# A change to a kernel

A Trainium2 kernel in raw Bass. Each change is traced through the code before it is run; then its result is given, and at the end why.

## The inputs

From the reference program:

~~~python
kernel_name = 'mk_adj_preln_d1_adj_r2_ddd8a1'
~~~

The reference program's inputs, by name, type and shape:

~~~text
x: float32 [64, 128, 128]
adj: float32 [64, 128, 128]
L0_gnn_w_se: float32 [3, 128]
L0_gnn_b_se: float32 [3]
L0_gnn_conv1_w: float32 [128, 128, 1]
L0_gnn_bn1_g: float32 [128]
L0_gnn_bn1_b: float32 [128]
L0_gnn_bn1_m: float32 [128]
L0_gnn_bn1_v: float32 [128]
L0_gnn_conv2_w: float32 [128, 128, 17]
L0_gnn_bn2_g: float32 [128]
L0_gnn_bn2_b: float32 [128]
L0_gnn_bn2_m: float32 [128]
L0_gnn_bn2_v: float32 [128]
L0_gnn_w_msg: float32 [128, 128]
L0_gnn_b_msg: float32 [128]
L0_gnn_w_ih: float32 [384, 256]
L0_gnn_b_ih: float32 [384]
L0_gnn_w_hh: float32 [384, 128]
L0_gnn_b_hh: float32 [384]
~~~

## The kernel

This version passes the check below. Parts that the changes do not touch are left out, as marked.

~~~python
from contextlib import ExitStack
import concourse.bass as bass
from concourse import mybir
F32 = mybir.dt.float32
F32R = mybir.dt.float32r
BF16 = mybir.dt.bfloat16
ALU = mybir.AluOpType
ACT = mybir.ActivationFunctionType
AX = mybir.AxisListType
EPS = 1e-5
GB = 4
QUAD = 32
def gnn_block(nc, x, adj, w_se, b_se, conv1_w, bn1_g, bn1_b, bn1_m, bn1_v, conv2_w, bn2_g, bn2_b, bn2_m, bn2_v,
              w_msg, b_msg, w_ih, b_ih, w_hh, b_hh, out):
    NB, N, D = x.shape
    NSE = w_se.shape[0]
    TAPS = conv2_w.shape[2]
    PB = 2 * GB
    NP = NB // PB
    GC = GB * N
    PC = PB * N
    MS = D + NSE + 1
    VN = N // 4
# ... lines 24 to 27 left out
    ctx = ExitStack()
    with ctx:
        def sb(name, shape, dt=F32):
            return ctx.enter_context(nc.sbuf_tensor(name, shape, dt))
        def sem(name):
            return ctx.enter_context(nc.semaphore(name))
        NVEC = 8 + NSE
        edge_m = [sb(f"edge_m{k}", [N, GC]) for k in range(2)]
        c1_nat, msg_nat = (edge_m[0][:, k * D:(k + 1) * D] for k in range(2))
        vecs = edge_m[0][0:NVEC, 2 * D:3 * D]
        vcol = sb("vcol", [D, NVEC])
        bn_rstd = sb("bn_rstd", [D, 2])
        bn_scale = sb("bn_scale", [D, 2])
        bn_ms = sb("bn_ms", [D, 2])
        bn_shift = sb("bn_shift", [D, 2])
        bias_row = sb("bias_row", [N, MS])
# ... lines 44 to 49 stand in the diff
                    "a": (C0, -1, SHIFTS4, 0), "a0": (PHASE + 0, 0, SHIFTS5, 0), "a1": (PHASE + 2, 0, SHIFTS5, 1),
                    "b": (C1, -1, SHIFTS4, 0), "b0": (PHASE + 1, 0, SHIFTS5, 0), "b1": (PHASE + 3, 0, SHIFTS5, 1)}
        FIRST_MAT, CONV1, count = {}, 0, 1
        for name, (_, _, shifts, _) in PRODUCTS.items():
            FIRST_MAT[name] = count
            count += len(shifts)
        HH = count
        IH, NMAT = HH + 3, HH + 9
        CONV_MATS = HH
        w_hi = sb("w_hi", [D, NMAT, D], F32R)
        w_lo = sb("w_lo", [D, NMAT, D], F32R)
        w_ms = sb("w_ms", [D, MS])
        ident = sb("ident", [128, 128])
        ident_b = sb("ident_b", [128, 128], BF16)
        halves = sb("halves", [128, PB])
        GD_AT, TAPS_AT, NAT_AT = 0, 9 * D, (9 + TAPS) * D
# ... lines 66 to 86 left out
        t_rz = placed(2 * GC).rearrange("n (g c) -> n g c", c=2 * D)
        n_buf = placed(GC).rearrange("n (g d) -> n g d", d=D)
# ... lines 89 to 93 left out
        adj_T = [sb(f"adj_T{k}", [N, GC]) for k in range(2)]
# ... lines 95 to 112 left out
        ms_b = sb("ms_b", [N, PB, MS])
# ... lines 114 to 117 left out
        dist_l = sb("dist_l", [N, PB, QUAD], BF16)
        dist_r = sb("dist_r", [N, PB, QUAD], BF16)
        dist_lT = sb("dist_lT", [128, 2, GB, N], BF16)
        dist_rT = sb("dist_rT", [128, 2, N], BF16)
        nmp_hi, nmp_lo = ([sb(f"nmp_{part}{i}", [D, GC], F32R) for i in range(3)] for part in ("hi", "lo"))
        conv_hi = sb("conv_hi", [D, PC], F32R)
        conv_lo = sb("conv_lo", [D, PC], F32R)
        banks = [ctx.enter_context(nc.psum_tensor(f"banks{k}", [128, 2 * GC], F32)) for k in range(4)]
        bank = [banks[k // 2][:, k % 2 * GC:(k % 2 + 1) * GC] for k in range(8)]
        B_CA, B_CB, B_R, B_Z, B_HN, B_N, B_F0, B_F1 = range(8)
        B_F = (B_F0, B_F1)
        vecs_in, msgw_in, c1_in, c2_in, gruw_in, bias_in = (sem(n) for n in (
            "vecs_in", "msgw_in", "c1_in", "c2_in", "gruw_in", "bias_in"))
        bn1_in, vecs_in_pool = sem("bn1_in"), sem("vecs_in_pool")
        x_in = [[sem(f"x_in{i}_{k}") for k in range(2)] for i in range(4)]
        adj_in_sem = [sem(f"adj_in_sem{k}") for k in range(2)]
        out_done = [sem(f"out_done{k}") for k in range(2)]
        const_set, dve_const = sem("const_set"), sem("dve_const")
        vecT_done, vcol_ready, bn_rstd_ready, bn_chain = (sem(n) for n in (
            "vecT_done", "vcol_ready", "bn_rstd_ready", "bn_chain"))
        gate_bias_in, gate_bias_ready = sem("gate_bias_in"), sem("gate_bias_ready")
        tapT_done, taps_ready_dve, taps_ready = (sem(n) for n in ("tapT_done", "taps_ready_dve", "taps_ready"))
        comb_g, comb_gcopy, comb_f, comb_copy, comb_last, comb_d = (sem(n) for n in (
            "comb_g", "comb_gcopy", "comb_f", "comb_copy", "comb_last", "comb_d"))
        msgT_done, w_ms_ready = sem("msgT_done"), sem("w_ms_ready")
        wT_done, w_hi_ready, w_lo_ready = sem("wT_done"), sem("w_hi_ready"), sem("w_lo_ready")
        stats_ready, parts_ready, parts2_ready, mean_ready, vareps_ready, rstd_ready, nbias_ready, xnorm_ready = (sem(n) for n in (
            "stats_ready", "parts_ready", "parts2_ready", "mean_ready", "vareps_ready", "rstd_ready", "nbias_ready", "xnorm_ready"))
        hT_done, hf_ready, hhi_ready, hg_ready, hlo_ready = (sem(n) for n in (
            "hT_done", "hf_ready", "hhi_ready", "hg_ready", "hlo_ready"))
        conv1_done, a1f_ready, sums_ready, a1hi_ready, a1lo_ready = (sem(n) for n in (
            "conv1_done", "a1f_ready", "sums_ready", "a1hi_ready", "a1lo_ready"))
        msg_done, msb_ready, msg_ready = sem("msg_done"), sem("msb_ready"), sem("msg_ready")
        ssq_ready, emb_ready, part_ready, rest_ready, dist_in_ready = (sem(n) for n in (
            "ssq_ready", "emb_ready", "part_ready", "rest_ready", "dist_in_ready"))
        distT_done, dlT_ready, drT_ready, adjT_ready, dist_done = (sem(n) for n in (
            "distT_done", "dlT_ready", "drT_ready", "adjT_ready", "dist_done"))
        edge_ready, edgem_ready = sem("edge_ready"), sem("edgem_ready")
        nmp_done, nmphi_ready, nmplo_ready = sem("nmp_done"), sem("nmphi_ready"), sem("nmplo_ready")
        product_done = {n: sem(f"{n}_done") for n in ("g", "g1", "a", "a1", "b", "b1")}
# ... lines 158 to 165 stand in the diff
            if value > 0:
                eng.wait_ge(s, value)
        def half(k):
            return slice(k * GC, (k + 1) * GC)
        def x_count(s):
            return 64 * (s // 4 + 1)
        def x_rows(s, k):
            return x[s * PB + k * GB:s * PB + (k + 1) * GB].rearrange("b (v r) d -> r v b d", r=4)
        def y_rows(s, b):
            return out[s * PB + b].rearrange("(v r) d -> r v d", r=4)
        UNITS = [slice(0, 2), slice(2, 4), slice(4, 6), slice(6, 8)]
        LAST_UNITS = UNITS[:3] + [slice(6, 7), slice(7, 8)]
        def units(s):
            return LAST_UNITS if s == NP - 1 else UNITS
        def unit_count(s, u):
            return len(UNITS) * s + u + 1
        def before_unit(s, u):
            return unit_count(s, u - 2) if u < 4 else unit_count(s, 1)
        def slots(s, u):
            first = units(s)[u].start % GB
            return slice(first, first + units(s)[u].stop - units(s)[u].start)
        def gate_bank(s, b):
            if s == NP - 1 and b >= GB:
                return (B_F0, B_F1, B_R, B_Z)[b - GB]
            return (B_R, B_Z, B_HN, B_N)[b % GB]
        def gate_cols(s, u, first, last):
            graphs = units(s)[u]
            b = gate_bank(s, graphs.start)
            if graphs.stop - graphs.start == 1:
                return bank[b][:, first:last].unsqueeze(1)
            return banks[b // 2][:, :].rearrange("n (g c) -> n g c", g=2)[:, :, first:last]
# ... lines 197 to 200 left out
        def blocks(first, last):
            return slice((VOFF + first) * GB, (VOFF + last) * GB)
        def twice(ap):
            return ap.unsqueeze(1).broadcast_to([128, 2, VC])
        TAP_GROUPS = (slice(1, 14, 4), slice(3, 16, 4), slice(2, 15, 4), slice(0, 13, 4), slice(16, 17))
        TAP_BANKS = (B_HN, B_N, B_F0, B_F1, B_HN)
        GRU_PARTS = ((HH, B_N), (IH, B_HN), (IH + 3, B_F1))
        SPLITS = {"conv1": (CONV1, bank[B_N][:, 0:D].unsqueeze(1)),
# ... lines 209 to 214 left out
        for i, (mat, at) in enumerate(GRU_PARTS):
            SPLITS[f"gru{i}"] = (mat, bank[at][:, 0:3 * D].rearrange("p (m d) -> p m d", d=D))
# ... lines 217 to 223 left out
        MSG_PARTS = ((0, 3), (3, 6), (6, 8))
        def msg_banks(t):
            return ((B_CB, B_R, B_Z), (B_F1, B_CB, B_CA))[t] if t < 2 else (B_R, B_Z, B_HN)
        def conv1_bank(t, k):
            return bank[B_F[k]] if t else bank[(B_CA, B_CB)[k]]
        def nmp_bank(t, k):
            return bank[((B_HN, B_N), (B_CA, B_CB), B_F)[min(t, 2)][k]]
# ... lines 231 to 234 left out
        def _(sp):
# ... lines 236 to 239 left out
            def load_adj(s, k):
                src = adj[s * PB + k * GB:s * PB + (k + 1) * GB].rearrange("b (c r) m -> c b (r m)", r=4)
                for i in range(4):
                    sp.dma_start(adj_in[k][i * QUAD:(i + 1) * QUAD, :, 3 - i:3 - i + 4 * N], src
# ... lines 244 to 257 left out
            sp.dma_start(gate_bias[:, N_COL:N_COL + D], b_ih[2 * D:3 * D].partition_broadcast(N)).then_inc(gate_bias_in, 16)
            sp.dma_start(gate_bias[:, RZ_COL:HN_COL], b_ih[0:2 * D].partition_broadcast(N)).then_inc(gate_bias_in, 16)
            sp.dma_start(gate_bias[:, HN_COL:GC], b_hh[2 * D:3 * D].partition_broadcast(N)).then_inc(gate_bias_in, 16)
# ... lines 261 to 268 left out
            def iteration(s):
                if s + 2 < NP:
# ... lines 271 to 273 left out
                if s > 0:
                    for b in range(PB):
                        sp.wait_ge(y_ready, unit_count(s - 1, b // 2))
                        store_y(s - 1, b)
                if s > 0 and s + 3 < NP:
# ... lines 279 to 281 left out
            for s in range(NP):
                iteration(s)
            for b in (0, 1, 2, 3, 4, 6):
                sp.wait_ge(y_ready, unit_count(NP - 1, b // 2))
                store_y(NP - 1, b)
            sp.wait_ge(out_done[0], 64 * NP)
            sp.wait_ge(out_done[1], 64 * NP)
        @block.gpsimd
        def _(pool):
# ... lines 291 to 296 left out
            pool.tensor_copy(ident_b[:, :], ident[:, :]).then_inc(const_set, 1)
# ... lines 298 to 302 left out
                pool.tensor_tensor(rstd[t % 3][:, graphs], var_eps[:, graphs], halves[:, graphs], ALU.pow
                                   ).then_inc(rstd_ready, 1)
                pool.wait_ge(rstd_ready, i + 1)
                pool.wait_ge(mean_ready, i + 1)
                pool.tensor_tensor(norm_bias[t % 3][:, graphs], neg_mean[:, graphs], rstd[t % 3][:, graphs], ALU.mult
                                   ).then_inc(nbias_ready, 1)
            pool.dma_start(bias_row[:, 0:D], b_msg.partition_broadcast(N)).then_inc(bias_in, 16)
            pool.dma_start(bias_row[:, D:D + NSE], b_se.partition_broadcast(N)).then_inc(bias_in, 16)
            norm_rstd(0, 0, slice(0, GB))
            norm_rstd(1, 0, slice(GB, PB))
            for i in range(2):
                col = slice(i, i + 1)
                pool.wait_ge(vcol_ready, i + 1)
                pool.tensor_scalar(bn_rstd[:, col], vcol[:, 4 * i + 3:4 * i + 4], EPS, None, ALU.add
                                   ).then_inc(bn_rstd_ready, 1)
                pool.wait_ge(bn_rstd_ready, 2 * i + 1)
# ... lines 319 to 325 stand in the diff
        def _(act):
            for k in range(2):
                for r in range(2, 4):
                    act.dma_start(x_slots[0][r * VN:(r + 1) * VN, k * GB:(k + 1) * GB, :], x_rows(0, k)[r]
                                  ).then_inc(x_in[0][k], 16)
            for row, src in enumerate((bn1_g, bn1_b, bn1_m, bn1_v)):
                act.dma_start(vecs[row:row + 1, :], src.rearrange("(a d) -> a d", a=1)).then_inc(bn1_in, 16)
            act.dma_start(vecs[8:NVEC, :], w_se).then_inc(vecs_in, 16)
            for row, src in enumerate((bn2_g, bn2_b, bn2_m)):
                act.dma_start(vecs[4 + row:5 + row, :], src.rearrange("(a d) -> a d", a=1)).then_inc(vecs_in, 16)
            def weights_high(name):
                mat, src = SPLITS[name]
                if name in ("conv1", "gru0", "gru1", "gru2"):
                    act.wait_ge(wT_done, ("conv1", "gru0", "gru1", "gru2").index(name) + 1)
                elif name in ("g0", "g1"):
                    act.wait_ge(comb_g, 1 if name == "g0" else 2)
                elif name in ("a", "b"):
                    act.wait_ge(comb_f, "ab".index(name) + 1)
                elif name == "g":
# ... lines 345 to 347 left out
                act.activation(w_hi[:, mat:mat + src.shape[1], :], src, ACT.Copy).then_inc(w_hi_ready, 1)
            def taps_out(c):
                act.wait_ge(tapT_done, c + 1)
                group = taps[:, TAP_GROUPS[c], :]
                act.activation(group, bank[TAP_BANKS[c]][:, 0:group.shape[1] * D].rearrange("p (m d) -> p m d", d=D),
                               ACT.Copy).then_inc(taps_ready, 1)
# ... lines 354 to 360 left out
            def h_nodes(s, k):
# ... lines 362 to 364 left out
                if s > 0:
                    act.wait_ge(y_ready, unit_count(s - 1, 2 * k + 1))
# ... lines 367 to 369 left out
            def g_copies():
                act.wait_ge(taps_ready_dve, 2)
                act.activation(g_d[:, 4, :], taps[:, 1, :], ACT.Copy, scale=-1.0).then_inc(comb_gcopy, 1)
                act.activation(g_d[:, 8, :], taps[:, 15, :], ACT.Copy).then_inc(comb_gcopy, 1)
            def tap_copies():
                act.wait_ge(taps_ready, 3)
                act.activation(f_first[0][:, 0, :], taps[:, 0, :], ACT.Copy).then_inc(comb_copy, 1)
                act.activation(f_first[1][:, 8, :], taps[:, 16, :], ACT.Copy).then_inc(comb_copy, 1)
                act.activation(f_d[1][:, 4, :], taps[:, 16, :], ACT.Copy).then_inc(comb_copy, 1)
            def last_tap_copy():
                act.wait_ge(comb_f, 1)
                act.activation(f_d[0][:, 4, :], f_first[0][:, 8, :], ACT.Copy).then_inc(comb_last, 1)
# ... lines 382 to 384 left out
            def h_columns(t, k):
# ... lines 386 to 388 left out
                act.activation(h_f[p][:, half(k)], bank[B_F[k]][:, :], ACT.Relu).then_inc(hf_ready, 1)
                act.activation(h_hi[p][:, half(k)], bank[B_F[k]][:, :], ACT.Relu).then_inc(hhi_ready, 1)
            def h_by_graph(t, k):
                act.wait_ge(hT_done, 2 * t + k + 1)
                act.activation(h_g[k].rearrange("p (b n) -> p b n", b=GB), by_graph(bank[B_F[k]]), ACT.Relu
# ... lines 394 to 400 left out
            def a1_high_sums(t):
                wait(act, product_done["b1"], t)
                act.wait_ge(sums_ready, 4 * (t + 1))
                act.activation(a1_hi[:, 4:9, :, blocks(-1, VN)], a1_f[:, 4:9, :, blocks(-1, VN)], ACT.Copy
                               ).then_inc(a1hi_ready, 1)
            def a1_high_phases(t):
                act.wait_ge(a1f_ready, 2 * t + 2)
                wait(act, product_done["b1"], t)
                act.activation(a1_hi[:, 0:4, :, blocks(0, VN)], a1_f[:, 0:4, :, blocks(0, VN)], ACT.Copy
                               ).then_inc(a1hi_ready, 1)
            def message_relu(t):
                act.wait_ge(msb_ready, 3 * (t + 1))
                act.activation(ms_b[:, :, 0:D], ms_b[:, :, 0:D], ACT.Relu).then_inc(msg_ready, 1)
            def dist_sides_out(t):
                act.wait_ge(distT_done, t + 1)
                wait(act, dist_done, 2 * t)
                for q in range(GB):
                    rows = slice(q * QUAD, (q + 1) * QUAD)
                    act.activation(dist_lT[rows, :, q, :],
                                   bank[B_F0][rows, 0:N].bitcast(BF16).rearrange("p (k n) -> p k n", k=2), ACT.Copy
                                   ).then_inc(dlT_ready, 1)
                act.activation(dist_rT[:, :, :], bank[B_F1][:, 0:N].bitcast(BF16).rearrange("p (k n) -> p k n", k=2),
                               ACT.Copy).then_inc(drT_ready, 1)
            def edges(t, k):
                act.wait_ge(dist_done, 2 * t + k + 1)
                wait(act, nmp_done, 2 * (t - 1) + k + 1)
                act.activation(edge_m[k][:, :], bank[dist_banks(t)[k]][:, :], ACT.Exp).then_inc(edge_ready, 1)
            def nmp_high(t, k):
                act.wait_ge(nmp_done, 2 * t + k + 1)
                act.activation(nmp_hi[nmp_half(t, k)][:, :], nmp_bank(t, k)[:, :], ACT.Copy).then_inc(nmphi_ready, 1)
            def g_scaled(s):
                act.wait_ge(product_done["g"], s + 1)
                wait(act, t_ready, s)
                if s == 0:
                    act.wait_ge(bn_chain, 6)
                    act.wait_ge(w_lo_ready, splits_until("g1"))
                act.activation(g_s, bank[B_CA][:, 0:VC], ACT.Identity, bias=bn_shift[:, 1:2], scale=bn_scale[:, 1:2]
                               ).then_inc(gs_ready, 1)
# ... lines 439 to 466 stand in the diff
                act.activation(t_rz[:, slots(s, u), :], gate_cols(s, u, RZ_COL, HN_COL), ACT.Tanh, scale=0.5
                               ).then_inc(rz_ready, 1)
            def gate_n(s, u):
                act.wait_ge(npre_ready, unit_count(s, u))
                act.activation(n_buf[:, slots(s, u), :], n_buf[:, slots(s, u), :], ACT.Tanh).then_inc(ngate_ready, 1)
            def first_pair():
                weights_high("conv1")
                h_columns(0, 0)
                h_columns(0, 1)
                act.wait_ge(bn_chain, 3)
                conv1_out(0, 0)
                h_by_graph(0, 0)
                conv1_out(0, 1)
                h_by_graph(0, 1)
                weights_high("g")
                g_copies()
# ... lines 483 to 492 left out
                message_relu(0)
                g_scaled(0)
                dist_sides_out(0)
                weights_high("a0")
                weights_high("a1")
                weights_high("b")
                x_normed(1, 0)
                x_normed(1, 1)
                weights_high("b0")
                h_copies(1, 0)
                weights_high("b1")
                edges(0, 0)
                h_copies(1, 1)
                edges(0, 1)
                weights_high("gru0")
# ... lines 508 to 532 stand in the diff
                edges(1, 1)
                a1_high_sums(1)
                gates_rz(0, 2)
                x_normed(2, 0)
                gate_n(0, 2)
                nmp_high(1, 0)
                x_normed(2, 1)
                nmp_high(1, 1)
                gates_rz(0, 3)
                h_by_graph(2, 0)
                h_by_graph(2, 1)
                h_columns(2, 0)
                h_columns(2, 1)
                a1_high_phases(1)
            def iteration(s):
                t = s + 1
                ahead = t < NP
                if s > 1:
                    gates_rz(s - 1, 3)
                    if ahead:
                        h_copies(t, 0)
                        h_copies(t, 1)
                gate_n(s - 1, 3)
                g_scaled(s)
                if ahead:
                    conv1_out(t, 0)
                    conv1_out(t, 1)
                    message_relu(t)
# ... lines 561 to 571 stand in the diff
                conv_high(s, 1)
                if ahead:
                    a1_high_sums(t)
                    a1_high_phases(t)
                if s + 2 < NP:
# ... lines 577 to 590 stand in the diff
                if s + 2 < NP:
                    x_normed(s + 2, 1)
                gates_rz(s, 2)
                gate_n(s, 2)
            first_pair()
            for s in range(1, NP):
                iteration(s)
            for u in (3, 4):
                gates_rz(NP - 1, u)
            for u in (3, 4):
                gate_n(NP - 1, u)
            for b, u in ((5, 2), (7, 4)):
                act.wait_ge(y_ready, unit_count(NP - 1, u))
                act.dma_start(y_rows(NP - 1, b), x_slots[(NP - 1) % 4][:, b, :]).then_inc(out_done[1], 16)
        @block.vector
        def _(dve):
# ... lines 607 to 611 left out
            dve.memset(w_ms[:, D + NSE:MS], 0.0).then_inc(dve_const, 1)
            dve.memset(bias_row[:, D + NSE:MS], 0.0).then_inc(dve_const, 1)
# ... lines 614 to 623 left out
            def x_moments(i, done, graphs):
# ... lines 625 to 628 left out
                dve.tensor_tensor(halves_diff[:, graphs], even, odd, ALU.subtract).then_inc(parts_ready, 1)
# ... lines 630 to 646 left out
            def h_low(t, k):
# ... lines 648 to 650 left out
                dve.tensor_tensor(h_lo[p][:, half(k)], h_f[p][:, half(k)], h_hi[p][:, half(k)].bitcast(F32),
                                  ALU.subtract).then_inc(hlo_ready, 1)
            def phase_sums(t):
# ... lines 654 to 656 left out
                here, back, ahead = blocks(0, VN), blocks(-1, VN), blocks(0, VN + 1)
                dve.tensor_tensor(a1_f[:, S0, :, here], a1_f[:, 1, :, here], a1_f[:, 2, :, here], ALU.add
                                  ).then_inc(sums_ready, 1)
                dve.tensor_tensor(a1_f[:, S1, :, back], a1_f[:, 3, :, back], a1_f[:, 0, :, ahead], ALU.add
                                  ).then_inc(sums_ready, 1)
                dve.tensor_tensor(a1_f[:, C0:C1 + 1, :, back], a1_f[:, 2:4, :, back], a1_f[:, 0:2, :, ahead], ALU.add
# ... lines 663 to 666 left out
            def a1_low_sums(t):
                dve.wait_ge(a1hi_ready, 2 * t + 1)
                dve.tensor_tensor(a1_lo[:, 4:9, :, blocks(-1, VN)], a1_f[:, 4:9, :, blocks(-1, VN)],
                                  a1_hi[:, 4:9, :, blocks(-1, VN)].bitcast(F32), ALU.subtract).then_inc(a1lo_ready, 1)
            def a1_low_phases(t):
                dve.wait_ge(a1hi_ready, 2 * t + 2)
                dve.tensor_tensor(a1_lo[:, 0:4, :, blocks(0, VN)], a1_f[:, 0:4, :, blocks(0, VN)],
                                  a1_hi[:, 0:4, :, blocks(0, VN)].bitcast(F32), ALU.subtract).then_inc(a1lo_ready, 1)
            def messages(t):
                wait(dve, nmp_done, 2 * t)
                for c, (b0, b1) in enumerate(MSG_PARTS):
                    dve.wait_ge(msg_done, 3 * t + c + 1)
                    dve.tensor_tensor(ms_b[:, b0:b1, :],
                                      bank[msg_banks(t)[c]][:, 0:(b1 - b0) * MS].rearrange("p (b m) -> p b m", m=MS),
                                      bias_row[:, :].unsqueeze(1).broadcast_to([N, b1 - b0, MS]), ALU.add
                                      ).then_inc(msb_ready, 1)
            def dist_sides(t):
                e = ms_b[:, :, D:D + NSE]
                dve.wait_ge(msb_ready, 3 * (t + 1))
# ... lines 686 to 693 left out
                dve.tensor_tensor(emb_rest[:, :, :], emb[:, :, :], emb_part[:, :, 0, :], ALU.subtract
# ... lines 695 to 700 left out
                dve.tensor_tensor(emb_part[:, :, 2, :], emb_rest[:, :, :], emb_part[:, :, 1, :], ALU.subtract
# ... lines 702 to 715 left out
            def adj_transposed(t, k):
                dve.wait_ge(adj_in_sem[k], 16 * (N // QUAD) * (t + 1))
# ... lines 718 to 720 left out
            def masked_edges(t, k):
                dve.wait_ge(adjT_ready, 2 * t + k + 1)
                dve.wait_ge(edge_ready, 2 * t + k + 1)
                dve.tensor_tensor(edge_m[k][:, :], adj_T[k][:, :], edge_m[k][:, :], ALU.mult).then_inc(edgem_ready, 1)
            def nmp_low(t, k):
                dve.wait_ge(nmphi_ready, 2 * t + k + 1)
                i = nmp_half(t, k)
                dve.tensor_tensor(nmp_lo[i][:, :], nmp_bank(t, k)[:, :], nmp_hi[i][:, :].bitcast(F32), ALU.subtract
                                  ).then_inc(nmplo_ready, 1)
            def both(ap):
                return ap.rearrange("p (q w) -> p q w", q=2)
            def common_part(s):
# ... lines 733 to 735 left out
                dve.scalar_tensor_tensor(both(t_sum), both(bank[B_CB][:, :]), bn_scale[:, 1:2], twice(g_s), ALU.mult,
# ... lines 737 to 745 left out
            def parity_part(s, e):
                dve.wait_ge(product_done["ab"[e]], s + 1)
                dve.wait_ge(h_added, 2 * s + e + 1)
                dve.scalar_tensor_tensor(both(pre[e]), twice(bank[B_CA][:, 0:VC]), bn_scale[:, 1:2], both(pre[e]),
                                         ALU.mult, ALU.add).then_inc((a_added, b_added)[e], 1)
            def conv_out(s, e, k):
# ... lines 752 to 756 left out
                product, rest = (ap.rearrange("p (q k w) -> p k q w", q=2, k=2)[:, k]
                                 for ap in (bank[B_CB][:, :], pre[e]))
                dve.scalar_tensor_tensor(to, product, bn_scale[:, 1:2], rest, ALU.mult, ALU.add
                                         ).then_inc(convf_ready, 1)
            def conv_low(s, k):
                dve.wait_ge(convhi_ready, 2 * s + k + 1)
                dve.scalar_tensor_tensor(conv_lo[:, half(k)], conv_f[:, half(k)], 0.0,
                                         conv_hi[:, half(k)].bitcast(F32), ALU.max, ALU.subtract
                                         ).then_inc(convlo_ready, 1)
            def n_hidden(s, u):
                dve.wait_ge(rz_ready, unit_count(s, u))
                wait(dve, y_ready, before_unit(s, u))
                dve.scalar_tensor_tensor(n_buf[:, slots(s, u), :], t_rz[:, slots(s, u), 0:D], 1.0,
                                         gate_cols(s, u, HN_COL, GC), ALU.add, ALU.mult).then_inc(hn_ready, 1)
            def n_argument(s, u):
                dve.wait_ge(hn_ready, unit_count(s, u))
                hidden = n_buf[:, slots(s, u), :]
                dve.scalar_tensor_tensor(hidden, hidden, 0.5, gate_cols(s, u, N_COL, N_COL + D), ALU.mult, ALU.add
                                         ).then_inc(npre_ready, 1)
# ... lines 776 to 778 left out
            def z_times_h(s, u):
                graphs = units(s)[u]
                dve.wait_ge(rz_ready, unit_count(s, u))
                dve.wait_ge(nodes_ready, PB * s + graphs.stop)
                rows = h_rows[:, graphs, :]
                dve.scalar_tensor_tensor(rows, t_rz[:, slots(s, u), D:2 * D], 1.0, rows, ALU.add, ALU.mult
                                         ).then_inc(zh_ready, 1)
            def add_x(s, u):
                graphs = units(s)[u]
                dve.wait_ge(zh_ready, unit_count(s, u))
                rows = h_rows[:, graphs, :]
                dve.scalar_tensor_tensor(rows, rows, 0.5, x_slots[s % 4][:, graphs, :], ALU.mult, ALU.add
# ... lines 791 to 794 left out
            def z_times_n(s, u):
                dve.wait_ge(ngate_ready, unit_count(s, u))
                gate = n_buf[:, slots(s, u), :]
                dve.scalar_tensor_tensor(gate, t_rz[:, slots(s, u), D:2 * D], 1.0, gate, ALU.subtract, ALU.mult
                                         ).then_inc(zn_ready, 1)
            def result(s, u):
                graphs = units(s)[u]
                dve.wait_ge(zn_ready, unit_count(s, u))
                dve.wait_ge(zx_ready, unit_count(s, u))
# ... lines 804 to 808 left out
            def weights_low(name):
                mat, src = SPLITS[name]
                part = slice(mat, mat + src.shape[1])
                dve.wait_ge(w_hi_ready, splits_until(name))
                dve.tensor_tensor(w_lo[:, part, :], src, w_hi[:, part, :].bitcast(F32), ALU.subtract
                                  ).then_inc(w_lo_ready, 1)
            def odd_differences(f):
# ... lines 816 to 818 left out
                dve.tensor_tensor(f_first[f][:, 1 - f:9 - f, :], even, taps[:, 1:16:2, :], ALU.subtract
                                  ).then_inc(comb_f, 1)
            def taps_out(c):
                dve.wait_ge(tapT_done, c + 1)
                group = taps[:, TAP_GROUPS[c], :]
                dve.tensor_copy(group, bank[TAP_BANKS[c]][:, 0:group.shape[1] * D].rearrange("p (m d) -> p m d", d=D)
                                ).then_inc(taps_ready_dve, 1)
            def first_differences():
                dve.wait_ge(taps_ready_dve, 2)
                dve.wait_ge(comb_gcopy, 2)
                dve.tensor_tensor(g_d[:, 0:4, :], taps[:, 3:16:4, :], taps[:, 1:14:4, :], ALU.subtract
                                  ).then_inc(comb_g, 1)
                dve.tensor_tensor(g_d[:, 5:8, :], taps[:, 3:12:4, :], taps[:, 5:14:4, :], ALU.subtract
                                  ).then_inc(comb_g, 1)
            def second_differences(f):
# ... lines 834 to 836 left out
                dve.tensor_tensor(f_d[f][:, 0:4, :], f_first[f][:, 0:8:2, :], f_first[f][:, 1:8:2, :], ALU.subtract
                                  ).then_inc(comb_d, 1)
                dve.wait_ge(comb_d, 2 * f + 1)
                dve.tensor_tensor(f_first[f][:, 2:9:2, :], f_first[f][:, 2:9:2, :], f_first[f][:, 1:8:2, :],
                                  ALU.subtract).then_inc(comb_d, 1)
            def norm_vectors():
                dve.wait_ge(vecT_done, 1)
                dve.tensor_copy(vcol[:, 0:4], bank[B_R][:, 0:4]).then_inc(vcol_ready, 1)
            def vector_columns():
                dve.wait_ge(vecT_done, 2)
                dve.tensor_copy(vcol[:, 4:NVEC], bank[B_R][:, QUAD + 4:QUAD + NVEC]).then_inc(vcol_ready, 1)
                dve.wait_ge(vcol_ready, 2)
                dve.tensor_copy(w_ms[:, D:D + NSE], vcol[:, 8:NVEC]).then_inc(w_ms_ready, 1)
            def norm_columns(i):
                col = slice(i, i + 1)
# ... lines 852 to 857 left out
                dve.tensor_tensor(bn_shift[:, col], vcol[:, 4 * i + 1:4 * i + 2], bn_ms[:, col], ALU.subtract).then_inc(bn_chain, 1)
            def first_pair():
                x_stats(0, 0)
                x_moments(0, GB, slice(0, GB))
                x_stats(0, 1)
                x_moments(1, PB, slice(GB, PB))
# ... lines 864 to 871 left out
                dve.tensor_copy(w_ms[:, 0:D], bank[B_Z][:, D:2 * D]).then_inc(w_ms_ready, 1)
# ... lines 873 to 894 left out
                x_moments(2, 2 * PB, slice(0, PB))
# ... lines 896 to 929 left out
                x_moments(3, 3 * PB, slice(0, PB))
# ... lines 931 to 949 left out
            def second_pair():
# ... lines 951 to 976 left out
                x_moments(4, 4 * PB, slice(0, PB))
# ... lines 978 to 987 left out
            def iteration(s):
                t = s + 1
                ahead = t < NP
                n_gate_in(s - 1, 3)
                if ahead:
# ... lines 993 to 996 left out
                if ahead:
# ... lines 998 to 1002 left out
                if ahead:
# ... lines 1004 to 1007 left out
                if ahead:
# ... lines 1009 to 1013 left out
                if s + 2 < NP:
                    x_stats(s + 2, 0)
                    x_stats(s + 2, 1)
                    x_moments(s + 3, PB * (s + 3), slice(0, PB))
# ... lines 1018 to 1021 left out
                if ahead:
# ... lines 1023 to 1025 left out
                if ahead:
                    nmp_low(t, 0)
                n_side(s, 0)
                if ahead:
# ... lines 1030 to 1036 left out
            for s in range(2, NP):
                iteration(s)
            last = NP - 1
            n_gate_in(last, 3)
            z_side(last, 3)
            n_gate_in(last, 4)
            z_side(last, 4)
            n_side(last, 3)
            n_side(last, 4)
        @block.tensor
        def _(pe):
            def split_product(out, mat, hi, lo, start, stop, done=None):
                pe.matmul(out, w_hi[:, mat, :], hi, start=start, stop=False)
                pe.matmul(out, w_hi[:, mat, :], lo, start=False, stop=False)
                final = pe.matmul(out, w_lo[:, mat, :], hi, start=False, stop=stop)
                if done is not None:
                    final.then_inc(done, 1)
            def conv2_product(s, name, first=0, stop=5):
                kind, begin, shifts, side = PRODUCTS[name]
                order = sorted(shifts, key=abs)
                dst = bank[B_CA if len(name) == 1 else B_CB][:, side * VC:(side + 1) * VC]
                dst = dst.rearrange("p (k w) -> p k w", k=2)
                if first == 0:
                    if s == 0:
                        split_done(splits_until(name))
                    if name == "g":
# ... lines 1063 to 1065 left out
                        if s == 1:
                            pe.wait_ge(nmplo_ready, 3)
                    elif name == "g0":
                        wait(pe, convf_ready, 4 * s)
                        if s == 0:
                            pe.wait_ge(msb_ready, 1)
                        if s == 1:
                            pe.wait_ge(nmplo_ready, 4)
                    elif name == "a":
                        pe.wait_ge(gs_ready, s + 1)
                    elif name == "a0":
# ... lines 1077 to 1079 left out
                    elif name == "b":
                        pe.wait_ge(a_added, s + 1)
                    elif name == "b0":
                        pe.wait_ge(convf_ready, 4 * s + 2)
                for shift in order[first:stop]:
                    lo, hi = max(0, begin - shift), min(VN, VN - shift)
                    cols = blocks(lo + shift, hi + shift)
                    final = shift == order[-1]
                    split_product(dst[:, :, lo * GB:hi * GB], FIRST_MAT[name] + shifts.index(shift), a1_hi[:, kind, :, cols],
                                  a1_lo[:, kind, :, cols], shift == order[0], final,
                                  product_done.get(name) if final else None)
            def h_transposes(t, k):
# ... lines 1092 to 1095 left out
                elif t == 2:
                    pe.wait_ge(dlT_ready, 2 * GB)
                    pe.wait_ge(drT_ready, 2)
                else:
                    wait(pe, nmplo_ready, 2 * (t - 1) + k + 1)
                for b in range(GB):
                    tr = pe.transpose(by_graph(bank[B_F[k]])[:, b], x_norm[:, k * GB + b, :], ident[:, :])
                tr.then_inc(hT_done, 1)
            def conv1(t, k):
# ... lines 1105 to 1109 left out
                if t == 1 and k == 1:
                    pe.wait_ge(msb_ready, 3 * t + 1)
                split_product(conv1_bank(t, k)[:, :], CONV1, h_hi[p][:, half(k)], h_lo[p][:, half(k)], True, True,
                              conv1_done)
            def messages(t):
# ... lines 1115 to 1117 left out
                for c, (b0, b1) in enumerate(MSG_PARTS):
# ... lines 1119 to 1124 left out
                    if t > 1:
                        pe.wait_ge(npre_ready, unit_count(t - 2, (2, 2, 3)[c]))
                    for b in range(b0, b1):
                        m = pe.matmul(bank[banks[c]][:, (b - b0) * MS:(b - b0 + 1) * MS],
                                      h_g[b // GB][:, b % GB * N:(b % GB + 1) * N], w_ms[:, :], start=True, stop=True)
                    m.then_inc(msg_done, 1)
            def dist_transposes(t):
                pe.wait_ge(dist_in_ready, DIST_OPS * (t + 1))
                pe.wait_ge(a1f_ready, 2 * t + 2)
                if t == 0:
                    pe.wait_ge(taps_ready, 2)
                for k in range(2):
                    cols = slice(k * N // 2, (k + 1) * N // 2)
                    for side, dst in ((dist_l, B_F0), (dist_r, B_F1)):
                        tr = pe.transpose(bank[dst][:, cols].bitcast(BF16),
                                          side[:, k * GB:(k + 1) * GB, :].rearrange("n b k -> n (b k)"), ident_b[:, :])
                tr.then_inc(distT_done, 1)
            def distances(t, k):
                pe.wait_ge(dlT_ready, GB * (t + 1))
                pe.wait_ge(drT_ready, t + 1)
# ... lines 1145 to 1160 stand in the diff
                if t == 0:
# ... lines 1162 to 1182 stand in the diff
                    gate_product(at[:, N_COL:HN_COL], IH + 3, nmp_hi[i][:, :], nmp_lo[i][:, :], b % GB, False)
            def gru_conv(s, graphs):
                for b in graphs:
                    k = b // GB
                    pe.wait_ge(convhi_ready, 2 * s + k + 1)
                    pe.wait_ge(convlo_ready, 2 * s + k + 1)
                    gate_product(bank[gate_bank(s, b)][:, N_COL:HN_COL], IH, conv_hi[:, half(k)], conv_lo[:, half(k)], b % GB,
                                 True, gru_done if b + 1 in [g.stop for g in units(s)] else None)
            def gru_unit(s, u):
                for b in range(units(s)[u].start, units(s)[u].stop):
                    gru_hidden(s, (b,))
                    gru_conv(s, (b,))
            def conv1_transpose():
                pe.wait_ge(c1_in, 16)
                pe.transpose(bank[B_N][:, 0:D], c1_nat[:, :], ident[:, :]).then_inc(wT_done, 1)
            def tap_transposes(c):
# ... lines 1199 to 1201 left out
                elif c == 2 or c == 3:
                    pe.wait_ge(hlo_ready, c - 1)
                    pe.wait_ge(hg_ready, c - 1)
                elif c == 4:
                    pe.wait_ge(taps_ready_dve, 1)
                for k, tap in enumerate(range(TAPS)[TAP_GROUPS[c]]):
                    tr = pe.transpose(bank[TAP_BANKS[c]][:, k * D:(k + 1) * D], taps_nat[:, tap, :], ident[:, :])
                tr.then_inc(tapT_done, 1)
            def gru_transposes(i):
                first, at = GRU_PARTS[i]
# ... lines 1212 to 1218 left out
                natural += [ih_nat[:, gate, part * D:(part + 1) * D] for part in range(2) for gate in (2, 0, 1)]
                for k in range(3):
                    tr = pe.transpose(bank[at][:, k * D:(k + 1) * D], natural[first - HH + k], ident[:, :])
# ... lines 1222 to 1225 left out
            def keep_warm(count):
                for _ in range(count):
                    pe.matmul(bank[B_CA][:, 0:128], ident[:, :], ident[:, :], start=True, stop=True)
            def first_pair():
# ... lines 1230 to 1233 left out
                pe.transpose(bank[B_Z][:, D:2 * D], msg_nat[:, :], ident[:, :]).then_inc(msgT_done, 1)
# ... lines 1235 to 1237 left out
                pe.transpose(bank[B_R][:, 0:4], vecs[0:4, :], ident[0:4, 0:4]).then_inc(vecT_done, 1)
# ... lines 1239 to 1247 left out
                pe.transpose(bank[B_R][:, QUAD:QUAD + NVEC], vecs[:, :], ident[0:NVEC, 0:NVEC]).then_inc(vecT_done, 1)
# ... lines 1249 to 1286 left out
            def iteration(s):
                t = s + 1
                ahead = t < NP
                if ahead:
                    h_transposes(t, 0)
                    h_transposes(t, 1)
                conv2_product(s, "g")
                conv2_product(s, "g0")
                if ahead:
                    messages(t)
                    conv1(t, 0)
                conv2_product(s, "g1")
                if ahead:
                    conv1(t, 1)
                conv2_product(s, "a")
                conv2_product(s, "a0", 0, 2)
                if ahead and s > 1:
                    dist_transposes(t)
                conv2_product(s, "a0", 2)
                conv2_product(s, "a1", 0, 3)
# ... lines 1307 to 1313 stand in the diff
                conv2_product(s, "b")
# ... lines 1315 to 1321 stand in the diff
                gru_conv(s, range(GB))
                if ahead:
                    aggregate(t, 0)
                    aggregate(t, 1)
                for u in range(2, len(units(s))):
                    gru_unit(s, u)
            first_pair()
            for s in range(1, NP):
                iteration(s)
INPUTS = ["x", "adj"] + ["L0_gnn_" + n for n in (
    "w_se", "b_se", "conv1_w", "bn1_g", "bn1_b", "bn1_m", "bn1_v", "conv2_w", "bn2_g", "bn2_b", "bn2_m", "bn2_v",
    "w_msg", "b_msg", "w_ih", "b_ih", "w_hh", "b_hh")]
def kernel(**inputs):
    import numpy as np
    import concourse.bacc as bacc
    from concourse.bass_utils import run_bass_kernel_spmd
# ... lines 1338 to 1346 left out
~~~

## The check

Each version is built for the chip and then run in the instruction-level simulator with its race detector on. The run must end, and the outputs must be finite and agree with the reference within bounds. A version can fail by a data race, a semaphore race, a deadlock, NaN or inf, wrong values, a read of memory that it has not written, or a refusal by the build. The simulator fills memory that was never written with NaN and refuses most reads of bytes that still belong to an earlier tile. The race detector takes semaphore waits and drains, with what follows from them, as order. Queue order serves between TensorE's matmuls and transposes, except in the row-tile case below; on another engine it does not order a compute instruction's write after an earlier compute instruction's read, whatever the distance. It also counts as data races, when nothing orders them, two engines on one PSUM bank and 32-partition quadrant, reads included; two matmuls from different row tiles of one tiling mode into one bank and quadrant; and two Pool instructions in which different Q7 cores both read or both write the same 16 partitions, the cores being counted from each operand's start partition. A wait on an engine's compute instruction covers its earlier compute instructions. Most reads of SBUF or PSUM bytes last written under another tensor's name are refused, padding included.

## Change 1, to the kernel above

~~~diff
--- before.py
+++ after.py
@@ -44,6 +44,8 @@
         N_COL, RZ_COL, HN_COL = 0, D, 3 * D
         gate_bias = sb("gate_bias", [N, GC])
         hidden_bias = sb("hidden_bias", [N, 2 * D])
+        bias_parts = sb("bias_parts", [N, GC], BF16)
+        part_rows = sb("part_rows", [N, N], BF16)
         PHASE, C0, C1, S0, S1, CS = 0, 4, 5, 6, 7, 8
         SHIFTS4, SHIFTS5 = (-2, -1, 0, 1), (-2, -1, 0, 1, 2)
         PRODUCTS = {"g": (CS, -1, SHIFTS4, 0), "g0": (S1, -1, SHIFTS4, 0), "g1": (S0, 0, SHIFTS5, 1),
@@ -158,8 +160,8 @@
         gs_ready, t_ready, h_added, a_added, b_added = (sem(n) for n in (
             "gs_ready", "t_ready", "h_added", "a_added", "b_added"))
         convf_ready, convhi_ready, convlo_ready = sem("convf_ready"), sem("convhi_ready"), sem("convlo_ready")
-        seed_ready, prime_done, gru_done, rz_ready, hn_ready, npre_ready = (sem(n) for n in (
-            "seed_ready", "prime_done", "gru_done", "rz_ready", "hn_ready", "npre_ready"))
+        bias_chain, gru_done, rz_ready, hn_ready, npre_ready = (sem(n) for n in (
+            "bias_chain", "gru_done", "rz_ready", "hn_ready", "npre_ready"))
         nodes_ready, zh_ready, zx_ready, ngate_ready, zn_ready, y_ready = (sem(n) for n in (
             "nodes_ready", "zh_ready", "zx_ready", "ngate_ready", "zn_ready", "y_ready"))
         def wait(eng, s, value):
@@ -319,7 +321,25 @@
                 pool.tensor_tensor(bn_rstd[:, col], bn_rstd[:, col], halves[:, col], ALU.pow).then_inc(bn_rstd_ready, 1)
             pool.wait_ge(gate_bias_in, 16 * 4)
             pool.tensor_tensor(gate_bias[:, RZ_COL:HN_COL], gate_bias[:, RZ_COL:HN_COL], hidden_bias[:, :], ALU.add
-                               ).then_inc(gate_bias_ready, 1)
+                               ).then_inc(bias_chain, 1)
+            pool.memset(part_rows[:, :], 0.0).then_inc(bias_chain, 1)
+            pool.wait_ge(bias_chain, 2)
+            for part in range(3):
+                pool.memset(part_rows[part * QUAD:part * QUAD + 1, :], 1.0).then_inc(bias_chain, 1)
+            pool.wait_ge(bias_chain, 5)
+            pool.tensor_copy(bias_parts[:, :], gate_bias[:, :]).then_inc(bias_chain, 1)
+            pool.wait_ge(bias_chain, 6)
+            pool.tensor_tensor(gate_bias[:, :], gate_bias[:, :], bias_parts[:, :], ALU.subtract).then_inc(bias_chain, 1)
+            pool.wait_ge(bias_chain, 7)
+            for part in (1, 2):
+                rows = slice(part * QUAD, (part + 1) * QUAD)
+                pool.tensor_copy(bias_parts[rows, :], gate_bias[rows, :]).then_inc(bias_chain, 1)
+            pool.wait_ge(bias_chain, 9)
+            pool.tensor_tensor(gate_bias[rows, :], gate_bias[rows, :], bias_parts[rows, :], ALU.subtract
+                               ).then_inc(bias_chain, 1)
+            pool.wait_ge(bias_chain, 10)
+            pool.tensor_copy(bias_parts[rows, :], gate_bias[rows, :]).then_inc(gate_bias_ready, 1)
+            pool.wait_ge(gate_bias_ready, 1)
             for t in range(1, NP):
                 norm_rstd(t + 1, t, slice(0, PB))
         @block.scalar
@@ -439,28 +459,6 @@
             def conv_high(s, k):
                 act.wait_ge(convf_ready, 4 * s + 3 + k)
                 act.activation(conv_hi[:, half(k)], conv_f[:, half(k)], ACT.Relu).then_inc(convhi_ready, 1)
-            def gate_seed(s, b):
-                if s == 0 and b == 0:
-                    act.wait_ge(gate_bias_ready, 1)
-                if b >= GB and s == NP - 1:
-                    if b < GB + 2:
-                        act.wait_ge(nmplo_ready, 2 * s + 2)
-                    else:
-                        act.wait_ge(npre_ready, unit_count(s, 0))
-                elif b >= GB:
-                    act.wait_ge(npre_ready, unit_count(s, (b - GB) // 2))
-                elif s == 0:
-                    if b < 2:
-                        act.wait_ge(edge_ready, 2)
-                    else:
-                        act.wait_ge(nmplo_ready, b - 1)
-                else:
-                    act.wait_ge(npre_ready, unit_count(s - 1, 2 + b // 2))
-                    if s + 1 < NP and b < 2:
-                        act.wait_ge(edge_ready, 2 * (s + 1) + b + 1)
-                    if s + 1 < NP and b == 2:
-                        act.wait_ge(prime_done, s)
-                act.activation(bank[gate_bank(s, b)][:, :], gate_bias[:, :], ACT.Copy).then_inc(seed_ready, 1)
             def gates_rz(s, u):
                 act.wait_ge(gru_done, unit_count(s, u))
                 wait(act, zn_ready, before_unit(s, u))
@@ -508,25 +506,17 @@
                 weights_high("gru1")
                 weights_high("gru2")
                 conv1_out(1, 0)
-                gate_seed(0, 0)
-                gate_seed(0, 1)
                 conv_high(0, 0)
                 nmp_high(0, 0)
                 nmp_high(0, 1)
                 conv_high(0, 1)
-                gate_seed(0, 2)
-                gate_seed(0, 3)
                 h_nodes(0, 0)
                 gates_rz(0, 0)
                 conv1_out(1, 1)
-                gate_seed(0, 4)
-                gate_seed(0, 5)
                 gate_n(0, 0)
                 message_relu(1)
                 gates_rz(0, 1)
                 dist_sides_out(1)
-                gate_seed(0, 6)
-                gate_seed(0, 7)
                 gate_n(0, 1)
                 h_nodes(0, 1)
                 edges(1, 0)
@@ -561,11 +551,6 @@
                     dist_sides_out(t)
                     edges(t, 0)
                     edges(t, 1)
-                for b in range(GB):
-                    gate_seed(s, b)
-                if not ahead:
-                    gate_seed(s, GB)
-                    gate_seed(s, GB + 1)
                 h_nodes(s, 0)
                 h_nodes(s, 1)
                 conv_high(s, 0)
@@ -577,14 +562,9 @@
                     x_normed(s + 2, 0)
                 gates_rz(s, 0)
                 gates_rz(s, 1)
-                if ahead:
-                    gate_seed(s, GB)
-                    gate_seed(s, GB + 1)
                 gate_n(s, 0)
                 if ahead:
                     nmp_high(t, 0)
-                gate_seed(s, GB + 2)
-                gate_seed(s, GB + 3)
                 gate_n(s, 1)
                 if ahead:
                     nmp_high(t, 1)
@@ -1145,16 +1125,8 @@
                 pe.wait_ge(msb_ready, 3 * t + (3 - k, 3, 1 + k)[min(t, 2)])
                 for b in range(GB):
                     m = pe.matmul(bank[dist_banks(t)[k]][:, b * N:(b + 1) * N], dist_lT[:, k, b, :], dist_rT[:, k, :],
-                                  start=b == 0, stop=True, skip_group_check=True)
+                                  start=True, stop=True)
                 m.then_inc(dist_done, 1)
-            def mark_written(t):
-                pe.wait_ge(msb_ready, 3 * t + 3)
-                first, last = (MSG_PARTS[2][1] - MSG_PARTS[2][0]) * MS, GC
-                middle = (first + last) // 2
-                for lo, hi in ((first, middle), (middle, last)):
-                    m = pe.matmul(bank[B_HN][:, lo:hi], ident_b[:, :], ident_b[:, 0:hi - lo], start=False, stop=True,
-                                  skip_group_check=True)
-                m.then_inc(prime_done, 1)
             def aggregate(t, k):
                 pe.wait_ge(msg_ready, t + 1)
                 pe.wait_ge(edgem_ready, 2 * t + k + 1)
@@ -1162,21 +1134,42 @@
                     pe.wait_ge(w_lo_ready, splits_until("gru1"))
                 for b in range(GB):
                     m = pe.matmul(by_graph(nmp_bank(t, k))[:, b], ms_b[:, k * GB + b, 0:D],
-                                  edge_m[k][:, b * N:(b + 1) * N], start=b == 0, stop=True, skip_group_check=True)
+                                  edge_m[k][:, b * N:(b + 1) * N], start=True, stop=True)
                 m.then_inc(nmp_done, 1)
             def gate_product(out, mat, hi, lo, b, stop, done=None):
                 high, low = by_graph(hi)[:, b], by_graph(lo)[:, b]
                 w_high, w_low = (w[:, mat:mat + 3, :].rearrange("i m o -> i (m o)") for w in (w_hi, w_lo))
-                pe.matmul(out, high, w_high, start=False, stop=False, skip_group_check=True)
-                pe.matmul(out, high, w_low, start=False, stop=False, skip_group_check=True)
-                final = pe.matmul(out, low, w_high, start=False, stop=stop, skip_group_check=True)
+                pe.matmul(out, high, w_high, start=False, stop=False)
+                pe.matmul(out, high, w_low, start=False, stop=False)
+                final = pe.matmul(out, low, w_high, start=False, stop=stop)
                 if done is not None:
                     final.then_inc(done, 1)
+            def gate_biases(s, b):
+                if s == 0 and b == 0:
+                    pe.wait_ge(gate_bias_ready, 1)
+                if s == NP - 1 and GB <= b < GB + 2:
+                    pe.wait_ge(nmplo_ready, 2 * s + 2)
+                elif s == NP - 1 and b >= GB:
+                    pe.wait_ge(npre_ready, unit_count(s, 0))
+                elif b >= GB:
+                    pe.wait_ge(npre_ready, unit_count(s, (b - GB) // 2))
+                elif s == 0:
+                    if b < 2:
+                        pe.wait_ge(edge_ready, 2)
+                    else:
+                        pe.wait_ge(nmplo_ready, b - 1)
+                else:
+                    pe.wait_ge(npre_ready, unit_count(s - 1, 2 + b // 2))
+                    if s + 1 < NP and b < 2:
+                        pe.wait_ge(edge_ready, 2 * (s + 1) + b + 1)
+                    if s + 1 < NP and b == 2:
+                        pe.wait_ge(msb_ready, 3 * (s + 1) + 3)
+                pe.matmul(bank[gate_bank(s, b)][:, :], part_rows[:, :], bias_parts[:, :], start=True, stop=False)
             def gru_hidden(s, graphs):
                 p = s % 2
                 for b in graphs:
                     k, at = b // GB, bank[gate_bank(s, b)]
-                    pe.wait_ge(seed_ready, PB * s + b + 1)
+                    gate_biases(s, b)
                     gate_product(at[:, RZ_COL:GC], HH, h_hi[p][:, half(k)], h_lo[p][:, half(k)], b % GB, False)
                     pe.wait_ge(nmplo_ready, 2 * s + k + 1)
                     i = nmp_half(s, k)
@@ -1307,7 +1300,6 @@
                 if ahead and s > 1:
                     distances(t, 0)
                     distances(t, 1)
-                    mark_written(t)
                 conv2_product(s, "a1", 3)
                 if s == 1:
                     dist_transposes(t)
@@ -1315,7 +1307,6 @@
                 if s == 1:
                     distances(t, 0)
                     distances(t, 1)
-                    mark_written(t)
                 conv2_product(s, "b0")
                 conv2_product(s, "b1")
                 gru_hidden(s, range(GB))
~~~

### Trace

1. The diff, in its order.
   - Adds SBUF `bias_parts` [N, GC] BF16 and `part_rows` [N, N] BF16.
   - Drops `seed_ready` and `prime_done`; adds `bias_chain`.
   - Pool: splits `gate_bias` into three BF16 parts, fills `part_rows`, moves `gate_bias_ready` to the end of the chain, and waits for it.
   - ACT: deletes `gate_seed` and all its calls.
   - PE: `distances` and `aggregate` use `start=True` for every b and lose `skip_group_check`; `mark_written` goes.
   - PE: `gate_product` loses `skip_group_check`; the new `gate_biases` holds the waits and one matmul per gate bank.

2. Shapes. `ident` is [128, 128] and the transposes give N = D = 128, so GC = 512 and VN = 32. `bias_parts` costs 1024 B per partition and `part_rows` 256 B. Growth is 1.25 KiB; the total cannot be formed from the printed lines.

3. Does the Pool chain compute the right rows?
   - The RZ add makes `bias_chain` 1 and the full memset makes it 2. After wait 2, rows 0, 32 and 64 become 1.0 (3, 4, 5).
   - After wait 5, the copy puts bf16(bias) in every row (6). After wait 6, `gate_bias` becomes the first residual r1 (7).
   - After wait 7, rows 32:64 and then 64:96 receive bf16(r1) (8, 9). `rows` stays 64:96.
   - After wait 9, `gate_bias[64:96]` becomes r2 (10). After wait 10, `bias_parts[64:96]` = bf16(r2).
   - Row 0 is therefore high, row 32 middle and row 64 low. `part_rows.T @ bias_parts` gives each output partition high + middle + low, about 24 bits of the bias. All other rows are finite and multiplied by 0. The values hold.

4. Do Pool cores race? The memset at partition 32 runs on core 0, while core 2 wrote that partition in the full memset; wait 2 stands between. The row-slice copies come after wait 7 and touch disjoint 16-partition groups. The subtract on 64:96 follows wait 9, and the last copy follows wait 10. Later full-width Pool work follows `pool.wait_ge(gate_bias_ready, 1)`. The Trainium skill's GPSIMD page says consecutive Pool instructions are no barrier between cores; here each dependent pair has a wait. Closed. All `bias_chain` increments come from Pool, so no foreign increment can meet its waits.

5. Who writes the sources? `gate_bias_in` reaches 64 before the add, covering the four bias loads. PE reads `bias_parts` and `part_rows` after `gate_bias_ready` 1, taken at s = 0, b = 0; nothing writes them afterwards. If b = 0 is the first gate graph, as the printed loops have it, this covers the rest.

6. Is the new matmul legal? Both operands are BF16 in SBUF with K = 128; the output is 128 x 512 fp32, one bank. `start=True` clears the bank's bits and sets all 512 columns, so the `start=False` products on 128:512 and 0:384 accumulate. The Trainium skill's PSUM page describes exactly this for `first_mm`. Columns 384:512 (HN) receive the bias and the hidden product. Correct.

7. Could the group check refuse it? The stop falls on columns 0:384 only. `conv2_product` already starts over the full shift-0 range, continues on narrower ranges and stops on a partial one without `skip_group_check`: for shift 2, `lo:hi` is 0:30 of 32. The same form is therefore already accepted. Between `gru_hidden(s, range(GB))` and `gru_conv(s, range(GB))`, `iteration` writes only `B_CA`/`B_CB` or nothing to the gate banks.

8. Does repeated `start=True` in `distances` and `aggregate` damage anything? Each clears bits, not data, and no later matmul accumulates onto those columns. `messages` already packs several `start=True` outputs in one bank. With the bias matmul starting each gate bank, bits need not be left set, so `mark_written` has no remaining purpose.

9. Is each gate bank free when its bias matmul writes it?
   - s = 0, b = 0, 1 (R, Z): `edge_ready` 2. The distance waits `(3 - k)` match message parts in Z and R, and the edge reads come last.
   - s = 0, b = 2, 3 (HN, N): `nmplo_ready` 1, 2. DVE's `nmp_low` itself waited for `nmphi_ready`, so both readers are done.
   - s = 0, b = 4..7: npre 1, 1, 2, 2.
   - Middle s = 2: b = 0, 1 wait npre 7 (`unit_count(1, 2)`) and edge 7, 8; b = 2 waits npre 8 and `msb_ready` 12, the read of message part 6:8 in HN; b = 3 waits npre 8.
   - Last s: b = 0..3 wait for units 2 and 3 of s-1; b = 4, 5 (F0, F1) wait `nmplo_ready` 2s+2; b = 6, 7 (R, Z) wait for unit 0.
   - npre also covers ACT's tanh read: `n_argument` waits `hn_ready`, and `n_hidden` waited `rz_ready`. No bank conflict.

10. Do PE's new waits create a cycle? Formerly PE waited `seed_ready` PB*s+b+1, and ACT reached that increment only after these same conditions. So PE waited for them all already. `prime_done` s stood for `msb_ready` 3t+3, now waited directly; messages(t) is issued earlier in the iteration. `gate_bias_ready` needs only DMAs and the BN columns. No new cycle appears.

11. Which later accesses leaned on the removed seed waits?
   - `gates_rz(0, 0)` writes `t_rz` in the placed area used by setup. It waits `gru_done` 1; PE passed `edge_ready` 2, `nmplo_ready` and the conv semaphores, which carry ACT's setup reads and DVE's.
   - `conv_high(s, k)` rewrites `conv_hi`; ACT already waited `gru_done` for unit 3 of s-1.
   - `nmp_high` waits `nmp_done`, which follows the PE reads of the recycled halves.
   - `h_nodes` waits `y_ready` for s > 0. `edges(1, ·)` comes after `gate_n(0, 1)`, which waits npre 2, the same as seeds 6 and 7.
   - `gru2` high weights: `nmphi_ready` comes after `weights_high("gru2")`, so `nmplo_ready` covers them. The DVE order for the low weights stands in lines left out and is unchanged.
   - PE order in `first_pair` is left out; nothing printed contradicts it.

12. Weighing. No printed line gives a fault. The riskiest access is the `start=True` bias matmul over a whole gate bank just read by two engines; `pe.wait_ge(npre_ready, ...)` closes it, joined by the edge, `nmplo_ready` and `msb_ready` waits. Remaining doubt lies in unseen `first_pair` lines and any ACT ordering that rested on seeds. The forecast is that the version passes.

Verdict before the run: it passes the check (chance of passing: 87 in 100).

### Result

The version passed the check. It also gave the right result on a Trainium2 chip.

## Why change 1 passed

A near version failed with a data race:

~~~text
RaceCondition: Serialization hazard (Pool instruction with Q7 core 0 reading SBUF partitions 64-79 then Pool instruction with Q7 core 4 reading SBUF partitions 64-79): the earlier instruction is Pool instruction #31 and engine Pool is only synchronized with Pool instructions through #30 when the current instruction issues; two Q7 cores both reading, or both writing, the same 16 SBUF partitions at the same time can corrupt data and hang the Pool engine (seen on trn2 hardware). Make the Pool engine wait for the earlier instruction's completion before it issues the current one.
Earlier instruction:
[cut]
~~~

From that version to this one:

~~~diff
--- before.py
+++ after.py
@@ -340,4 +340,5 @@
             pool.wait_ge(bias_chain, 10)
             pool.tensor_copy(bias_parts[rows, :], gate_bias[rows, :]).then_inc(gate_bias_ready, 1)
+            pool.wait_ge(gate_bias_ready, 1)
             for t in range(1, NP):
                 norm_rstd(t + 1, t, slice(0, PB))
~~~

The place where this most easily breaks is the end of the new Pool chain. The last row-slice instructions start at partition 64, so core 0 serves partitions 64-79. Full-width Pool instructions start at partition 0, so core 4 serves those same partitions. The last slice instruction is `pool.tensor_copy(bias_parts[rows, :], gate_bias[rows, :]).then_inc(gate_bias_ready, 1)`, with `rows` left at 64:96. Next comes `norm_rstd(t + 1, t, slice(0, PB))`, whose printed operands are full width.

The line that keeps them apart is `pool.wait_ge(gate_bias_ready, 1)`. The near version differs only by lacking it. Its message names core 0 reading partitions 64-79, then core 4 reading 64-79, with Pool synchronized only through #30 when #31 is the earlier instruction. #31 is likely that last copy, and the second is likely the first `ALU.pow` of the next `norm_rstd`; the message is cut before naming them.

The two share no data, so the rule is not a dependency rule: two Q7 cores may not both read, or both write, the same 16 partitions unordered. That rule comes from the check's text and the message. Inside the chain, the waits on `bias_chain` at 2, 5, 6, 7, 9 and 10 separate every change between full-width and sliced operands. On PE, `start=True` over the whole gate bank replaces both seed and mark, behind the former seed's bank waits.

The trace in hindsight. The forecast was right. Step 4 decided it: it set the slice instructions against full-width work and quoted the closing wait, which the near version's failure confirms. It argued from "each dependent pair has a wait"; the pair in the message is two reads, not a dependence, yet the line it named covers it. One reason in step 10 is too narrow: it says that `gate_bias_ready` needs only DMAs and the BN columns, but the Pool queue first runs `norm_rstd(0, 0, slice(0, GB))` and `norm_rstd(1, 0, slice(GB, PB))`, which wait for DVE's `mean_ready`. Those calls stood before `gate_bias_ready` already, so its finding of no new cycle stands. The bank waits in step 9 recount: for s = 2, npre 7 and 8, edge 7 and 8, msb 12. Step 9 leaned on `dist_banks`, whose definition is left out, and steps 10 and 11 on the unprinted PE order in `first_pair`. The pass settles, for the check, the group-check doubt of step 7, the space total left open in step 2 and the ordering once carried by the seeds. The separate chip run gave the right result.

To carry over. When Pool instructions on a partition slice such as 64:96 are added beside full-width ones, count the Q7 cores from each operand's start and look for a completion wait or an explicit drain wherever different cores both read, or both write, the same 16 partitions, including after the last slice instruction and where both only read.
